# A change to a kernel

A Trainium2 kernel in raw Bass. Each change is traced through the code before it is run; then its result is given, and at the end why.

## The inputs

From the reference program:

~~~python
kernel_name = 'mk_gnn_preln_d4_gnn_r8_c3aec7'
~~~

The reference program's inputs, by name, type and shape:

~~~text
x: float32 [1250, 512]
src: int32 [20000]
dst: int32 [20000]
edge_type_2: int32 [20000]
node_vec1: float32 [1250, 1]
L0_gnn_f_w1: float32 [64, 16]
L0_gnn_f_b1: float32 [16]
L0_gnn_f_w2: float32 [16, 16]
L0_gnn_f_b2: float32 [16]
L0_gnn_s1_w: float32 [4, 16, 512]
L0_gnn_s1_b: float32 [4, 512]
L0_gnn_b1_w: float32 [4, 16, 512]
L0_gnn_b1_b: float32 [4, 512]
L0_gnn_wq: float32 [4, 512, 512]
L0_gnn_bq: float32 [4, 512]
L0_gnn_wk: float32 [4, 512, 512]
L0_gnn_bk: float32 [4, 512]
L0_gnn_wv: float32 [4, 512, 512]
L0_gnn_bv: float32 [4, 512]
L0_gnn_wo: float32 [4, 512, 512]
L0_gnn_bo: float32 [4, 512]
L0_gnn_s2_w: float32 [4, 16, 512]
L0_gnn_s2_b: float32 [4, 512]
L0_gnn_b2_w: float32 [4, 16, 512]
L0_gnn_b2_b: float32 [4, 512]
L0_gnn_m_w1: float32 [4, 512, 512]
L0_gnn_m_b1: float32 [4, 512]
L0_gnn_m_w2: float32 [4, 512, 512]
L0_gnn_m_b2: float32 [4, 512]
L1_gnn_wc: float32 [512, 512]
L1_gnn_wn: float32 [512, 512]
L1_gnn_bias: float32 [512]
L2_gnn_basis1: float32 [30, 512, 512]
L2_gnn_att1: float32 [2, 30]
L2_gnn_gate_w1: float32 [2, 512, 1]
L2_gnn_root1: float32 [512, 512]
L2_gnn_bias1: float32 [512]
L2_gnn_basis2: float32 [30, 512, 512]
L2_gnn_att2: float32 [2, 30]
L2_gnn_gate_w2: float32 [2, 512, 1]
L2_gnn_root2: float32 [512, 512]
L2_gnn_bias2: float32 [512]
L3_gnn_label: int32 [1]
L3_gnn_W1_l: float32 [512, 512]
L3_gnn_W1_r: float32 [512, 512]
L3_gnn_b1: float32 [512]
L3_gnn_W2_l: float32 [512, 512]
L3_gnn_W2_r: float32 [512, 512]
L3_gnn_b2: float32 [512]
~~~

## The kernel

This version passes the check below. Parts that the changes do not touch are left out, as marked.

~~~python
from contextlib import ExitStack
import numpy as np
import concourse.bass as bass
from concourse import mybir
F32, F32R, F16, BF16 = mybir.dt.float32, mybir.dt.float32r, mybir.dt.float16, mybir.dt.bfloat16
I32 = mybir.dt.int32
ALU, ACT, AX = mybir.AluOpType, mybir.ActivationFunctionType, mybir.AxisListType
N, D, E = 1250, 512, 20000
P = 125
T = N // P
KD = D // 128
HEADS, BLOCKS, BASES = 4, 4, 30
DH = D // HEADS
COND, FREQS = 16, 32
EC = E // P
BUCKETS = 2 * T
RUNS = 4
PLACE = T * N + 12
GROUP, STEPS = 512, 4
GROUPS = (E + BUCKETS * (GROUP - 1)) // GROUP
SLOTS = GROUPS * STEPS
QUARTER = 314
HALF = 2 * QUARTER
HALVES = (0, N - HALF)
COLS = ((0, 418), (418, 416), (834, 416))
WIDE = ((0, 512), (512, 512), (1024, 226))
# ... lines 27 to 33 stand in the diff
PARTS = {None: range(6), 0: range(0, 1), 1: range(1, 4), 2: range(4, 6), 3: range(2, 6)}
TILES_BEFORE = (4, 7)
POST_BANKS = (4, 5, 2, 6, 7)
EARLY, LATE = 18, 12
class Job:
    def __init__(self, slot, full, reuse, emptied):
        self.slot, self.full, self.reuse, self.emptied = slot, full, reuse, emptied
class Walk:
# ... lines 42 to 113 left out
        self.n, self.slot, self.kind, self.h, self.j, self.before = n, n % 2, kind, h, j, before
# ... lines 115 to 131 left out
def build(nc, a, out):
    stack = ExitStack()
    with stack:
        def sem(name):
            return stack.enter_context(nc.semaphore(name))
        def sb_in(ctx):
            return lambda name, shape, dt: ctx.enter_context(nc.sbuf_tensor(name, shape, dt))
# ... lines 139 to 144 left out
        yT = sb("yT", [128, KD, N], F32)
# ... lines 146 to 153 left out
        var = sb("var", [P, T], F32)
        rstd = sb("rstd", [P, T], F32)
        nmr = sb("nmr", [P, T], F32)
        mhalf = sb("mhalf", [P, T], F32)
# ... lines 158 to 164 left out
        ps = stack.enter_context(nc.psum_tensor("ps", [128, 8 * 512], F32))
        def in_banks(p, c0):
            return ps[0:p, c0:c0 + 1024].rearrange("p (b n) -> p b n", n=512)[:, :, 0:QUARTER]
        def in_quarters(rows):
            return rows.rearrange("p (b n) -> p b n", n=QUARTER)
        def lin_ps(job, parts, n, c0=0):
            return ps[0:parts, 3072 + 512 * job.slot + c0:3072 + 512 * job.slot + c0 + n]
        def post_ps(job, parts, n, c0=0):
            b = 512 * POST_BANKS[job.slot] + c0
            return ps[0:parts, b:b + n]
        def score_ps(slot):
            return in_banks(P, slot * 1024)
        o_ps = ps[:, 2048:3072]
        o_halves = in_banks(128, 2048)
        def scale_ps(t):
            return ps[0:P, (t % 2) * 1024:(t % 2) * 1024 + D]
        def turn_ps(t):
            return ps[:, (t % 2) * 1024 + 512:(t % 2) * 1024 + 1024].rearrange("p (k n) -> p k n", k=KD)
        lin_full = sem("lin_full")
        lin_empty = [sem(f"lin_empty{s}") for s in range(2)]
        consts_set = sem("consts_set")
        edges_in = sem("edges_in")
        payload_ready = sem("payload_ready")
# ... lines 188 to 194 stand in the diff
        onehot_used = sem("onehot_used")
        group_full = sem("group_full")
        run_ready = sem("run_ready")
        bucket_placed = sem("bucket_placed")
        places_ready = sem("places_ready")
        ct2_out = [sem(f"ct2_out{t}") for t in range(T // 2)]
        ct_ready = sem("ct_ready")
# ... lines 202 to 209 left out
        zexp_ready = sem("zexp_ready")
        var_ready = sem("var_ready")
        rstd_ready = sem("rstd_ready")
        norm_ready = sem("norm_ready")
        tile_var = sem("tile_var")
        tile_rstd = sem("tile_rstd")
        tile_norm = sem("tile_norm")
        xn_ready = sem("xn_ready")
        x0_ready = sem("x0_ready")
        scale_full = sem("scale_full")
        stage_in = sem("stage_in")
        cw_ready = sem("cw_ready")
        cond_hi = sem("cond_hi")
        scaled_ready = sem("scaled_ready")
        turn_full = sem("turn_full")
        turned_ready = sem("turned_ready")
# ... lines 226 to 240 left out
        cw_hi = sem("cw_hi")
# ... lines 242 to 245 left out
        def turned_counts(s):
            return prob[:].rearrange("p s n -> p (s n)").bitcast(F16)[:, (s % 3) * N:(s % 3 + 1) * N]
# ... lines 248 to 250 left out
        def per_node_rows(dt, half):
            return typed[:, half * (PLACE // 2):(half + 1) * (PLACE // 2)].bitcast(dt)[:, 0:T * N].rearrange("p (t n) -> p t n", n=N)
        ct, typed1, mneg = per_node_rows(F16, 0), per_node_rows(F16, 1), per_node_rows(BF16, 1)
        condS = sk("condS", [128, N + 2], F32R)
        ident16 = sk("ident16", [P, P], F16)
        fw2 = sk("fw2", [96, 128], F32)
        fb1 = sk("fb1", [96, 1], F32)
# ... lines 258 to 260 left out
        noise = yT[0:2 * FREQS, 0, :]
        turns = yT[0:2 * FREQS, 1, :]
        whole = yT[0:2 * FREQS, 2, :]
        emb = yT[0:2 * FREQS, 3, :]
        z = hidT[0:96, 0, 0:418]
        zexp = hidT[0:96, 1, 0:418]
        silu = hidT[0:96, 2, 0:418]
        adj = ExitStack()
        sa = sb_in(adj)
# ... lines 270 to 276 stand in the diff
        bk = sa("bk", [128, GROUPS + 1], F32)
# ... lines 278 to 284 stand in the diff
        slot_row = sa("slot_row", [P, EC], F32)
        slot_col = sa("slot_col", [P, EC], F32)
# ... lines 287 to 293 stand in the diff
        key = sa("key", [P, EC], F32)
        bucket_iota = sa("bucket_iota", [P, BUCKETS], F32)
        oh = sa("oh", [P, BUCKETS, EC], F32)[:]
        incl = big[0:P, 0:BUCKETS * EC].rearrange("p (b c) -> p b c", c=EC)
        bsum = sa("bsum", [P, EC], F32)
        cnt = sa("cnt", [P, BUCKETS], F32)
        tri = sa("tri", [P, P], F32)
        ones_sq = sa("ones_sq", [P, 128], F32)
        toti = sa("toti", [128, BUCKETS], I32)
        ngr = sa("ngr", [128, BUCKETS], F32)
        base = sa("base", [P, BUCKETS], F32)
        base2 = sa("base2", [P, BUCKETS], F32)
        pos = sa("pos", [P, EC], F32)
        posi = sa("posi", [P, EC], I32)
        ia = sa("ia", [P, EC], I32)
        ib = sa("ib", [P, EC], I32)
        ic = sa("ic", [P, EC], I32)
# ... lines 311 to 321 left out
        qk_hi = sl("qk_hi", [128, 2, 2, N], F32R)
        qk_lo = sl("qk_lo", [128, 2, 2, N], F32R)
        prob = sl("prob", [P, 3, HALF], F32)
        pacc = sl("pacc", [P, N], F32)
        oT = sl("oT", [128, N], F32)
        xn = pacc[:, 0:2 * D].rearrange("p (s d) -> p s d", d=D)
        y = prob[:].rearrange("p s n -> p (s n)")[:, 0:2 * D].rearrange("p (s d) -> p s d", d=D)
        skip_x_last = prob[:].rearrange("p s n -> p (s n)")[:, 2 * D:3 * D]
        cw = sl("cw", [128, 4, D], F32R)
        stage = oT[:, 0:2 * D].rearrange("p (a d) -> p a d", d=D)
# ... lines 332 to 346 left out
        py = so("py", [P, 2, D], F32)
# ... lines 348 to 396 left out
        def _(sp):
            for dst_, name in ((esrc, "src"), (edst, "dst"), (etyp, "edge_type_2")):
                sp.dma_start(dst_[:], a[name].rearrange("(p c) -> p c", c=EC)).then_inc(edges_in, 16)
# ... lines 400 to 408 left out
            sp.wait_ge(payload_ready, 1)
            sp.dma_start(stage, a["cw1"][0]).then_inc(stage_in, 16)
# ... lines 411 to 415 left out
            def load_second_matrices(i):
                sp.wait_ge(cw_ready, at(i, 2, 1))
                sp.dma_start(stage, a["cw2"][i]).then_inc(stage_in, 16)
# ... lines 419 to 428 left out
            sp.wait_ge(bucket_placed, GROUPS)
# ... lines 430 to 435 left out
            for i in range(BLOCKS):
# ... lines 437 to 439 left out
                sp.wait_ge(lin_full, g["v"][-1].full)
                load(0, "wo", i)
                sp.wait_ge(lin_full, g["proj"][HEADS - 1][-1].full)
# ... lines 443 to 457 left out
                sp.wait_ge(lin_full, g["out"][HEADS - 1][-1].full)
# ... lines 459 to 461 left out
                if i + 1 < BLOCKS:
                    sp.dma_start(stage, a["cw1"][i + 1]).then_inc(stage_in, 16)
                    basis_chunks(4, EARLY + 2)
                    sp.wait_ge(lin_full, g["up"][-1].full)
                    load(1, "wq", i + 1)
                    sp.wait_ge(lin_full, g["down"][0].full)
# ... lines 468 to 472 left out
                    sp.wait_ge(lin_full, g["down"][-1].full)
                    load(2, "wk", i + 1)
                else:
                    sp.wait_ge(turned_ready, 2 * BLOCKS * T)
# ... lines 477 to 488 left out
            for n, (chunk, _) in enumerate(MIX):
# ... lines 490 to 511 left out
        def _(pool):
            def drained_inc(s):
                nc.gpsimd.drain().then_inc(s, 1)
            nc.gpsimd.iota(bucket_iota[:], pattern=[[1, BUCKETS]], base=0, channel_multiplier=0,
                           allow_small_or_imprecise_dtypes=True)
            nc.gpsimd.memset(zero[:], 0.0)
            nc.gpsimd.memset(tri[:], 1.0)
            nc.gpsimd.memset(ones_sq[:], 1.0)
            nc.gpsimd.memset(ident[:], 0.0)
# ... lines 521 to 526 stand in the diff
            nc.gpsimd.iota(gi[:], pattern=[[1, GROUPS + 1]], base=0, channel_multiplier=0,
                           allow_small_or_imprecise_dtypes=True)
            nc.gpsimd.iota(col_iota[:], pattern=[[1, N]], base=1, channel_multiplier=0,
                           allow_small_or_imprecise_dtypes=True)
            for half in range(2):
                rows = slice(half * FREQS, (half + 1) * FREQS)
                nc.gpsimd.drain()
                nc.gpsimd.iota(freq[rows, :], pattern=[[0, 1]], base=1, channel_multiplier=1,
                               allow_small_or_imprecise_dtypes=True)
                nc.gpsimd.memset(quarter[rows, :], 0.25 * half)
            nc.gpsimd.drain()
            nc.gpsimd.affine_select(out=tri[:], in_=tri[:], compare_op=ALU.is_gt, fill=0.0, base=0,
                                    pattern=[[1, P]], channel_multiplier=-1)
            nc.gpsimd.affine_select(out=ident[:], in_=ident[:], compare_op=ALU.not_equal, fill=1.0, base=0,
# ... lines 541 to 564 stand in the diff
                mine = cw[:, 2 * ln:2 * ln + 2, :]
                nc.gpsimd.tensor_tensor(mine, stage, zcol[:].unsqueeze(1).to_broadcast([128, 2, D]), ALU.add)
                nc.gpsimd.drain()
                for rows in (slice(32, 64), slice(96, 128)):
                    nc.gpsimd.tensor_tensor(mine[rows], stage[rows], mine[rows].bitcast(F32), ALU.subtract)
                    nc.gpsimd.drain()
            def tile_powers(k):
                for t in range(T):
                    tile_power(k * T + t)
            for i in range(BLOCKS):
                for half in range(2):
# ... lines 576 to 582 left out
                    if half:
                        if i == BLOCKS - 1:
                            pool.wait_ge(xn_ready, at(i, 2 * T, 2 * T))
# ... lines 586 to 589 left out
                    pool.wait_ge(xn_ready, at(i, 2 * T, T))
# ... lines 591 to 599 left out
                    for h in range(HEADS):
                        for j in range(2 * T):
                            n = h * 2 * T + j
                            c0 = HALF * (j // T)
                            nn = HALVES[j // T] + HALF - c0
# ... lines 605 to 608 left out
                            if j % T == 0:
                                nc.gpsimd.tensor_tensor(pacc[:, c0:c0 + nn], prob[:, n % 3, p0:p0 + nn],
                                                        zcol[0:P, :].to_broadcast([P, nn]), ALU.add).then_inc(psum_done, 1)
# ... lines 612 to 616 left out
            def late_load(dst_, src_, job, signal):
                pool.wait_ge(post_full, job.full)
# ... lines 619 to 638 left out
        def _(dve):
# ... lines 640 to 655 left out
            V.tensor_tensor_scan(incl.rearrange("p b c -> p (b c)"), oh.rearrange("p b c -> p (b c)"),
                                 zero[0:P, :].to_broadcast([P, BUCKETS * EC]), 0.0, ALU.add, ALU.add)
            V.tensor_scalar(src1[:], esrc[:], 1.0, None, ALU.add)
            V.scalar_tensor_tensor(out=dst1[:], in0=bsum[:], scalar=-float(P), in1=key[:],
                                   op0=ALU.mult, op1=ALU.add)
            V.drain()
            V.tensor_copy(cnt[:, 0:1], incl[:, 0, EC - 1:EC])
            V.tensor_tensor(cnt[:, 1:], incl[:, 1:, EC - 1], incl[:, 0:BUCKETS - 1, EC - 1], ALU.subtract)
            V.drain().then_inc(ecount_ready, 1)
            V.tensor_scalar(dst1[:], dst1[:], 1.0, None, ALU.add)
            dve.wait_ge(lin_full, jt.full)
            V.tensor_scalar(toti[:], lin_ps(jt, 128, BUCKETS), float(GROUP - 1), None,
                            ALU.add).then_inc(lin_empty[jt.slot], 1)
            V.tensor_copy(base[:], lin_ps(jb, P, BUCKETS)).then_inc(lin_empty[jb.slot], 1)
# ... lines 670 to 674 left out
            V.tensor_tensor_scan(egr[:], ngr[:], zero[:].to_broadcast([128, BUCKETS]), 0.0, ALU.add, ALU.add)
# ... lines 676 to 678 left out
            V.scalar_tensor_tensor(out=base[:], in0=base2[:], scalar=float(GROUP), in1=base[:],
                                   op0=ALU.mult, op1=ALU.add)
            V.drain()
            V.tensor_tensor(base[:, 1:], base[:, 1:], incl[:, 0:BUCKETS - 1, EC - 1], ALU.subtract)
            V.drain()
            V.tensor_tensor(incl, incl, base[:].unsqueeze(2).to_broadcast([P, BUCKETS, EC]), ALU.add)
            V.drain()
            V.tensor_tensor(incl, incl, oh, ALU.mult)
            V.drain()
            V.tensor_reduce(pos[:], incl.rearrange("p b c -> p c b"), AX.X, ALU.add)
            V.drain()
            V.tensor_scalar(posi[:], pos[:], -1.0, None, ALU.add)
            V.drain()
            V.tensor_scalar(ia[:], posi[:], 9, 2, ALU.logical_shift_right, ALU.logical_shift_left)
# ... lines 693 to 699 stand in the diff
            V.drain().then_inc(payload_ready, 1)
            def first_phases():
                dve.wait_ge(phase_ready, 16)
                dve.wait_ge(pre_in, 176)
                V.tensor_scalar(turns, noise, freq[:], 1.0 / 16.0, ALU.mult, ALU.mult)
                V.drain()
                V.tensor_scalar(turns, turns, quarter[:], None, ALU.add)
# ... lines 707 to 711 left out
            def first_statistics(t):
# ... lines 713 to 716 left out
                if t == T - 1:
                    V.drain()
                    V.tensor_scalar(var[:], mv[:, :, 1], EPS, None, ALU.add).then_inc(var_ready, 1)
            def first_shifts():
                dve.wait_ge(rstd_ready, 1)
                V.scalar_tensor_tensor(out=nmr[:], in0=mv[:, :, 0], scalar=-1.0, in1=rstd[:],
                                       op0=ALU.mult, op1=ALU.mult).then_inc(norm_ready, 1)
            def matrices_low(signal, count):
                dve.wait_ge(signal, count)
                for rows in (slice(32, 64), slice(96, 128)):
                    V.tensor_tensor(cw[rows, 0:2, :], stage[rows], cw[rows, 0:2, :].bitcast(F32), ALU.subtract)
                V.drain().then_inc(cw_ready, 1)
            def finish_silu():
                dve.wait_ge(zexp_ready, 1)
                V.tensor_scalar(zexp, zexp, 1.0, None, ALU.add)
                V.drain()
                V.reciprocal(zexp, zexp)
                V.drain()
                V.tensor_tensor(silu, z, zexp, ALU.mult)
# ... lines 736 to 738 left out
            cj = [walk.take() for _ in range(3)]
            def cond_low(n):
                (c0, nn), job = COLS[n], cj[n]
                dve.wait_ge(cond_hi, n + 1)
                V.scalar_tensor_tensor(out=condS[64:128, c0:c0 + nn],
                                       in0=ps[64:128, 3072 + 512 * job.slot:3072 + 512 * job.slot + nn],
                                       scalar=fb2[64:128, :], in1=condS[64:128, c0:c0 + nn].bitcast(F32),
                                       op0=ALU.add, op1=ALU.subtract).then_inc(lin_empty[job.slot], 1)
            def tile_statistics(t):
# ... lines 748 to 752 left out
                V.tensor_scalar(var[:, t:t + 1], mv[:, t, 1:2], EPS, None, ALU.add).then_inc(tile_var, 1)
            def tile_shift(k, t):
                dve.wait_ge(tile_rstd, k * T + t + 1)
                V.scalar_tensor_tensor(out=nmr[:, t:t + 1], in0=mv[:, t, 0:1], scalar=-1.0, in1=rstd[:, t:t + 1],
                                       op0=ALU.mult, op1=ALU.mult).then_inc(tile_norm, 1)
            def tile_scale(k, t):
                n = k * T + t
                dve.wait_ge(scale_full, n + 1)
                dve.wait_ge(xn_ready, n + 1)
                if t >= 2:
                    dve.wait_ge(turn_full, n - 1)
                V.scalar_tensor_tensor(out=y[:, t % 2, :], in0=scale_ps(t), scalar=1.0, in1=xn[:, t % 2, :],
                                       op0=ALU.add, op1=ALU.mult).then_inc(scaled_ready, 1)
# ... lines 766 to 777 left out
            def add_v(g, t):
                job = g["v"][t]
                dve.wait_ge(lin_full, job.full)
                V.tensor_tensor(vrow[:, t, :], lin_ps(job, P, D), brow[:, 0, :], ALU.add).then_inc(lin_empty[job.slot], 1)
            def first_norm_step(n):
                if n < T:
                    dve.wait_ge(x0_ready, n + 1)
# ... lines 785 to 793 left out
            V.memset(condS[:, N:N + 2].bitcast(F32), 0.0)
            first_phases()
            for c in range(EC):
                if c >= 4:
                    dve.wait_ge(edge_placed, c - 3)
                V.tensor_scalar(slot_hot[:, c % 4, 0, :], col_iota[0:P, 0:SLOTS], slot_col[:, c:c + 1], src1[:, c:c + 1],
                                ALU.is_equal, ALU.mult)
                V.tensor_scalar(slot_hot[:, c % 4, 1, :], col_iota[0:P, 0:SLOTS], slot_col[:, c:c + 1], dst1[:, c:c + 1],
                                ALU.is_equal, ALU.mult).then_inc(slot_hot_ready, 1)
                n, rest = divmod(c - NORM_AT, NORM_EVERY)
                if rest == 0 and n >= 0:
                    first_norm_step(n)
                t, rest = divmod(c - STATS_AT, 2)
                if rest == 0 and 0 <= t < T:
                    first_statistics(t)
                if c == LOW_AT:
                    matrices_low(cw_hi, 1)
                if c == SILU_AT:
                    finish_silu()
                if c == SHIFTS_AT:
                    first_shifts()
                if c in COND_LOW_AT:
                    cond_low(COND_LOW_AT.index(c))
            V.tensor_tensor(gcmp[:], egr[:].unsqueeze(1).to_broadcast([128, GROUPS + 1, BUCKETS]),
                            gi[:].unsqueeze(2).to_broadcast([128, GROUPS + 1, BUCKETS]), ALU.is_le)
            V.drain()
            V.tensor_reduce(bk[:], gcmp[:], AX.X, ALU.add)
            V.drain()
            V.tensor_scalar(bk[:], bk[:], float(BUCKETS - 1), None, ALU.min)
            V.drain()
            V.tensor_tensor(same[:], bk[:, 0:GROUPS], bk[:, 1:GROUPS + 1], ALU.is_equal)
            V.tensor_scalar(placef[:], bk[:, 0:GROUPS], float(T), float(PLACE - T * N), ALU.is_ge, ALU.mult)
            V.drain()
            V.scalar_tensor_tensor(out=placef[:], in0=bk[:, 0:GROUPS], scalar=float(N), in1=placef[:],
                                   op0=ALU.mult, op1=ALU.add)
# ... lines 829 to 836 stand in the diff
            V.tensor_copy(ident_r[:, 0:P], ident[0:P, 0:P])
            V.memset(two_rows[0:1, :].bitcast(F32), 1.0)
            V.memset(two_rows[32:33, :].bitcast(F32), 1.0)
            V.drain().then_inc(blk_done, 1)
            for g in range(GROUPS):
                if g >= 2:
                    dve.wait_ge(onehot_used, STEPS * (g - 1))
                V.tensor_tensor(onehot_dst[:, g % 2, :, :], col_iota[:, 0:P].unsqueeze(1).to_broadcast([128, STEPS, P]),
                                es[:, 1, g * STEPS:(g + 1) * STEPS].unsqueeze(2).to_broadcast([128, STEPS, P]), ALU.is_equal)
                if g:
                    if g >= 3:
                        dve.wait_ge(group_full, g - 2)
                    V.tensor_scalar(carry[:, g % 2, :], ident16[:], same[0:P, g - 1:g], None, ALU.mult).then_inc(carry_ready, 1)
                for j in range(STEPS):
# ... lines 851 to 853 left out
                    V.tensor_scalar(onehot_src[:, n % 4, :], col_iota[:], es[:, 0, n:n + 1], None, ALU.is_equal).then_inc(onehot_ready, 1)
            def add_counts(t):
                if t == 0:
                    dve.wait_ge(bucket_placed, GROUPS)
                V.tensor_tensor(ct[:, t, :], ct[:, t, :], typed1[:, t, :], ALU.add).then_inc(ct_ready, 1)
            def mask_row(s):
# ... lines 860 to 862 left out
                V.tensor_scalar(mneg[:, s, :], turned_counts(s), 0.0, -BIG, ALU.is_equal, ALU.mult).then_inc(mneg_ready, 1)
            for i in range(BLOCKS):
# ... lines 865 to 870 left out
                def low_part(h, n):
                    job = g["proj"][h][n]
                    which, (c0, nn) = n // 3, COLS[n % 3]
                    dve.wait_ge(hi_ready, at(i, 6 * HEADS, 6 * h + n + 1))
                    V.scalar_tensor_tensor(out=qk_lo[:, h % 2, which, c0:c0 + nn], in0=lin_ps(job, 128, nn),
                                           scalar=bcol[:, which, h:h + 1],
                                           in1=qk_hi[:, h % 2, which, c0:c0 + nn].bitcast(F32),
                                           op0=ALU.add, op1=ALU.subtract).then_inc(lin_empty[job.slot], 1)
                def masked_max(h, j):
# ... lines 880 to 882 left out
                    V.tensor_tensor_reduce(out=score_ps(s.slot), in0=score_ps(s.slot), in1=in_quarters(mneg[:, t, c0:c0 + HALF]),
                                           scale=1.0, scalar=-BIG, op0=ALU.add, op1=ALU.max,
# ... lines 885 to 922 left out
                def add_out(h, t):
                    job = g["out"][h][t]
                    dve.wait_ge(lin_full, job.full)
                    V.scalar_tensor_tensor(out=x[:, t, :], in0=lin_ps(job, P, D), scalar=rden[:, t:t + 1],
                                           in1=x[:, t, :], op0=ALU.mult, op1=ALU.add).then_inc(lin_empty[job.slot], 1)
# ... lines 928 to 939 left out
                for h in range(HEADS):
                    if h == 1:
                        dve.wait_ge(xbias_done, i + 1)
                    for job in g["mrow"][h][-2:]:
                        dve.wait_ge(lin_empty[job.slot], job.emptied)
                    for j in range(2 * T):
                        n = h * 2 * T + j
                        t, c0, nn = j % T, HALVES[j // T], HALF
# ... lines 948 to 951 left out
                        V.scalar_tensor_tensor(out=prob[:, n % 3, 0:nn], in0=prob[:, n % 3, 0:nn], scalar=BIG,
                                               in1=ct[:, t, c0:c0 + nn], op0=ALU.min, op1=ALU.mult).then_inc(prob_ready, 1)
# ... lines 954 to 961 left out
                    dve.wait_ge(lin_full, job.full)
                    V.tensor_scalar(rden[:], lin_ps(job, P, T), 1.0e-30, None, ALU.max).then_inc(lin_empty[job.slot], 1)
# ... lines 964 to 968 left out
                def mix_lite(b0, b1):
                    for b in range(b0, b1):
                        u = i * BASES + b
                        dve.wait_ge(lite_in[u % 4], 16 * (u // 4 + 1))
                        for r in range(2):
                            scale = att_w[:, r, b:b + 1]
# ... lines 975 to 991 left out
                def add_down(t):
                    job = g["down"][t]
                    dve.wait_ge(lin_full, job.full)
                    V.tensor_tensor(x[:, t, :], x[:, t, :], lin_ps(job, P, D), ALU.add).then_inc(lin_empty[job.slot], 1)
# ... lines 996 to 1009 left out
            def mix(n):
                for _ in range(n):
# ... lines 1012 to 1018 left out
                    for r in relations:
                        acc = mixed[1][r][:, k, :]
                        scale = att_w[:, r, b:b + 1]
# ... lines 1022 to 1048 left out
            def add_to(rows, t, job, scale=None):
                dve.wait_ge(post_full, job.full)
# ... lines 1051 to 1054 left out
            def gate_logits(layer, t):
# ... lines 1056 to 1058 left out
                for r in range(2):
                    V.tensor_tensor_reduce(out=ps[0:P, 0:D], in0=py[:, t % 2, :], in1=gate_row[layer][:, r, :],
                                           scale=1.0, scalar=0.0, op0=ALU.mult, op1=ALU.add,
# ... lines 1062 to 1093 left out
            for r in range(2):
                split_rows(g["msg", 0, r], lambda t: gate[:, t, r:r + 1], 1, None if r else one_relation)
                for t, job in enumerate(g["agg", 0, r]):
                    if r == 0:
                        dve.wait_ge(post_full, job.full)
# ... lines 1099 to 1108 left out
            for r in range(2):
# ... lines 1110 to 1112 left out
                for t, job in enumerate(g["agg", 1, r]):
# ... lines 1114 to 1122 left out
            for t in range(T):
                job = g["mean3", 0][t]
                dve.wait_ge(post_full, job.full)
                V.scalar_tensor_tensor(out=agg[:, t, :], in0=post_ps(job, P, D), scalar=per_in[:, t:t + 1],
                                       in1=brow[:, 0, :], op0=ALU.mult, op1=ALU.add).then_inc(post_empty[job.slot], 1)
# ... lines 1128 to 1138 left out
                V.drain().then_inc(tile_ready, 1)
        @block.scalar
        def _(act):
            A = nc.scalar
            walk = Walk()
            walk.take(), walk.take()
            hj = [walk.take() for _ in range(3)]
            cj = [walk.take() for _ in range(3)]
# ... lines 1147 to 1188 stand in the diff
                             ACT.Copy).then_inc(bucket_placed, 1)
            def copy_turned(s):
                act.wait_ge(crow_ps_full, s + 1)
                if s >= 3:
                    act.wait_ge(crow_out[s % 3], 16 * (s // 3))
                    act.wait_ge(mneg_ready, s - 2)
                src_ps = o_ps[0:P, :].bitcast(F16)
                for t0, nt in ((0, 8), (8, T - 8)):
                    last = A.activation(turned_counts(s)[:, t0 * P:(t0 + nt) * P].rearrange("p (t n) -> p t n", n=P),
                                        src_ps[:, t0 * 128:t0 * 128 + nt * (P + 1)].rearrange("p (t n) -> p t n", n=P + 1)[:, :, 0:P],
                                        ACT.Copy, accum_out=edges_out[:, s, t0 // 8:t0 // 8 + 1])
                last.then_inc(crow_copied, 1)
            for i in range(BLOCKS):
                g = plan_block(walk, i == 0)
                act.wait_ge(blkc_in, at(i, 32, 32))
                def high_part(h, n):
                    job = g["proj"][h][n]
                    which, (c0, nn) = n // 3, COLS[n % 3]
                    act.wait_ge(lin_full, job.full)
                    A.activation(qk_hi[:, h % 2, which, c0:c0 + nn], lin_ps(job, 128, nn), ACT.Identity,
                                 bias=bcol[:, which, h:h + 1]).then_inc(hi_ready, 1)
# ... lines 1210 to 1212 left out
                def max_row(h):
                    for n, job in enumerate(g["mrow"][h]):
                        t0, t1 = 4 * n, min(4 * n + 4, T)
                        act.wait_ge(lin_full, job.full)
                        A.activation(shift[:, t0 * P:t1 * P].rearrange("o (t n) -> o t n", n=P),
                                     lin_ps(job, P, (t1 - t0) * (P + 1)).rearrange("o (t n) -> o t n", n=P + 1)[:, :, 0:P],
                                     ACT.Copy).then_inc(lin_empty[job.slot], 1)
                def copy_o(h, half):
# ... lines 1221 to 1223 left out
                    if h and half == 0:
                        act.wait_ge(lin_full, g["out"][h - 1][-1].full)
                    if half:
                        act.wait_ge(o_copied, at(i, 2 * HEADS, 2 * h + 1))
                    A.activation(in_quarters(oT[:, HALVES[half]:HALVES[half] + HALF]), o_halves, ACT.Copy).then_inc(o_copied, 1)
                if i == 0:
                    act.wait_ge(bucket_placed, GROUPS)
                high_parts(0)
                A.activation(bias_r[:], brow[:, 2, :], ACT.Copy).then_inc(bias_hi, 1)
# ... lines 1233 to 1242 left out
                for h in range(HEADS):
                    for j in range(2 * T):
                        n = h * 2 * T + j
                        act.wait_ge(shifted, at(i, EXPS, n + 1))
                        A.activation(prob[:, n % 3, :], prob[:, n % 3, :], ACT.Exp, scale=DH ** -0.5).then_inc(exp_done, 1)
# ... lines 1248 to 1260 left out
                for n, job in enumerate(g["up"]):
                    k, (c0, nn) = n % KD, COLS[n // KD]
                    act.wait_ge(lin_full, job.full)
                    A.activation(hidT[:, k, c0:c0 + nn], lin_ps(job, 128, nn), ACT.Relu,
                                 bias=bcol[:, 2, k:k + 1]).then_inc(lin_empty[job.slot], 1)
                    if i == 0 and n < T:
                        A.activation(junk, ct[:, n, :], ACT.Copy, accum_out=per_in[:, n:n + 1])
                        A.drain().then_inc(edges_counted, 1)
                    if n == 5 and i + 1 < BLOCKS:
                        act.wait_ge(stage_in, at(i, 32, 48))
                        A.activation(cw[:, 0:2, :], stage, ACT.Copy).then_inc(cw_hi, 1)
# ... lines 1272 to 1274 left out
            def row(stream, t, src_, func, ready, first):
# ... lines 1276 to 1281 left out
                if stream in POST_NORM:
                    A.activation(py[:, t % 2, :], src_[:, t, :], func, bias=nmr[:, t:t + 1],
                                 scale=rstd[:, t:t + 1]).then_inc(row_ready, 1)
                else:
                    A.activation(py[:, t % 2, :], src_[:, t, :], func).then_inc(row_ready, 1)
            def copy_row(stream, t, to):
                act.wait_ge(rows_turned, T * stream + t + 1)
                A.activation(to[:, :, t * P:(t + 1) * P], turn_ps(t)[:, :, 0:P], ACT.Copy).then_inc(rows_copied, 1)
            converted = []
            def convert_counts(counts, gathers, t):
                n = len(converted)
                if n >= 2:
                    act.wait_ge(post_full, converted[n - 2].full)
                A.activation(counts_r[:, n % 2, :, :], counts[:, :, t * P:(t + 1) * P], ACT.Copy).then_inc(counts_ready, 1)
                converted.append(gathers[t])
            def high_parts_and_counts(jobs, counts, gathers, scale=None, rows=None, signal=None):
                for t, job in enumerate(jobs):
                    act.wait_ge(post_full, job.full)
                    A.activation(pieces[:, 0, t, :], post_ps(job, P, D), ACT.Copy,
                                 scale=1.0 if scale is None else scale(t)).then_inc(first_piece, 1)
# ... lines 1302 to 1315 left out
            def gate_power(layer):
                act.wait_ge(gate_read, T * (layer + 1))
                A.activation(gate[:].rearrange("p t r -> p (t r)"), gate[:].rearrange("p t r -> p (t r)"), ACT.Exp, scale=-1.0)
                A.drain().then_inc(gate_exp, 1)
# ... lines 1320 to 1331 left out
            high_parts_and_counts(g["msg", 0, 1], ct2, g["agg", 0, 1], lambda t: gate[:, t, 1:2],
                                  rows=(TURN2, agg, ACT.Relu, agg_ready, 0, hidT))
            gate_power(1)
            high_parts_and_counts(g["msg", 1, 0], ct, g["agg", 1, 0], lambda t: gate[:, t, 0:1])
            high_parts_and_counts(g["msg", 1, 1], ct2, g["agg", 1, 1], lambda t: gate[:, t, 1:2],
                                  rows=(NORM3, x, ACT.Relu, *normed(NORM3), yT))
# ... lines 1338 to 1341 left out
        def _(pe):
            mm = nc.tensor.matmul
            walk = Walk()
            def reuse(job):
                if job.reuse is not None:
                    pe.wait_ge(lin_empty[job.slot], job.reuse)
# ... lines 1348 to 1350 left out
            mm(lin_ps(jb, P, BUCKETS), tri[:], cnt[:], start=True, stop=True).then_inc(lin_full, 1)
            mm(lin_ps(jt, 128, BUCKETS), ones_sq[:], cnt[:], start=True, stop=True).then_inc(lin_full, 1)
            hj = [walk.take() for _ in range(3)]
            cj = [walk.take() for _ in range(3)]
            first = plan_block(walk, True)
            def row_product(job, lhs, t, weight):
                reuse(job)
                for k in range(KD):
                    last = mm(lin_ps(job, P, D), lhs[:, k, t * P:(t + 1) * P], weight[:, k, :],
                              start=(k == 0), stop=(k == KD - 1))
                last.then_inc(lin_full, 1)
            def norm_scale(k, t):
                ln = k % 2
                mm(scale_ps(t), condS[:, t * P:(t + 1) * P], cw[:, 2 * ln, :], start=True, stop=True).then_inc(scale_full, 1)
            def norm_turn(k, t):
                ln, n = k % 2, k * T + t
                pe.wait_ge(scaled_ready, n + 1)
                if t >= 2:
                    pe.wait_ge(turned_ready, n - 1)
                for c in range(KD):
                    o = turn_ps(t)[:, c, 0:P + 1]
                    mm(o, cw[:, 2 * ln + 1, c * 128:(c + 1) * 128], condS[:, t * P:(t + 1) * P + 1],
                       start=True, stop=False)
                    last = mm(o[:, 0:P], y[:, t % 2, c * 128:(c + 1) * 128], ident[0:P, 0:P], start=False, stop=True)
                last.then_inc(turn_full, 1)
            def first_norm_step(n):
                if n == 0:
                    pe.wait_ge(cw_ready, 1)
                    for job in cj[-2:]:
                        pe.wait_ge(lin_empty[job.slot], job.emptied)
                if 3 <= n < T + 3:
                    norm_turn(0, n - 3)
                if 1 <= n <= T:
                    norm_scale(0, n - 1)
                if 4 <= n < T + 4:
                    t = n - 4
                    if t == 0:
                        pe.wait_ge(w_in[0], 16)
# ... lines 1389 to 1397 stand in the diff
                    pe.wait_ge(emb_ready, 2)
                    for k, job in enumerate(hj):
                        reuse(job)
                        mm(lin_ps(job, 96, 418), fw1[:], emb[:, 416 * k:416 * k + 418], start=True, stop=True).then_inc(lin_full, 1)
                if c in COND_AT:
                    pe.wait_ge(silu_ready, 1)
                    k = COND_AT.index(c)
                    (c0, nn), job, rows = COLS[k], cj[k], slice(32 * k, 32 * k + COND)
                    reuse(job)
                    mm(lin_ps(job, 128, nn), fw2[rows, :], silu[rows, c0 - 416 * k:c0 - 416 * k + nn],
                       start=True, stop=True).then_inc(lin_full, 1)
# ... lines 1409 to 1414 stand in the diff
                    pe.wait_ge(bucket_placed, g - 1)
                for j in range(STEPS):
                    n = g * STEPS + j
                    pe.wait_ge(onehot_ready, n + 1)
                    for c0, nn in WIDE:
                        last = mm(ps[0:P, (g % 2) * 1536 + c0:(g % 2) * 1536 + c0 + nn], onehot_dst[:, g % 2, j, :],
                                  onehot_src[:, n % 4, c0:c0 + nn], start=(j == 0), stop=(g == 0 and j == STEPS - 1))
                    last.then_inc(onehot_used, 1)
                if g:
                    pe.wait_ge(carry_ready, g)
# ... lines 1425 to 1431 stand in the diff
                if s:
                    pe.wait_ge(crow_copied, s)
                dst_ps = o_ps[0:P, :].bitcast(F16)
                for t in range(T):
                    if s == 0:
                        pe.wait_ge(ct_ready, t + 1)
                    c0 = t * (P + 1) if t < 8 else 1024 + (t - 8) * (P + 1)
                    last = nc.tensor.transpose(dst_ps[:, c0:c0 + P], ct[:, t, s * P:(s + 1) * P], ident16[:])
                last.then_inc(crow_ps_full, 1)
            def col_product(job, lhs, chunk, weight, m):
                c0, nn = COLS[chunk]
                reuse(job)
                for k in range(KD):
                    last = mm(lin_ps(job, 128, nn), weight[:, k, m * 128:(m + 1) * 128], lhs[:, k, c0:c0 + nn],
                              start=(k == 0), stop=(k == KD - 1))
                last.then_inc(lin_full, 1)
            def norm_tiles(k, update, product):
                for t in range(T + 3):
# ... lines 1450 to 1457 left out
                    if t == T - 1:
                        pe.wait_ge(turned_ready, k * T + TILES_BEFORE[0])
                        product(0)
                    if t == T:
                        pe.wait_ge(turned_ready, k * T + TILES_BEFORE[1])
                        product(1)
                pe.wait_ge(turned_ready, (k + 1) * T)
            def first_products(i, g):
                def product(n):
                    if n == 0:
                        pe.wait_ge(w_in[1], at(i, 32, 16))
                    col_product(g["proj"][0][n], yT, n, w[1], 0)
# ... lines 1470 to 1479 left out
            for i in range(BLOCKS):
# ... lines 1481 to 1486 left out
                def projected(h):
                    for job in g["proj"][h][-2:]:
                        pe.wait_ge(lin_empty[job.slot], job.emptied)
# ... lines 1490 to 1505 left out
                def exp_scores(h, j):
# ... lines 1507 to 1509 left out
                    rows = slice(t * P, (t + 1) * P)
# ... lines 1511 to 1529 left out
                def max_row(h):
                    pe.wait_ge(neg_max_ready, at(i, HEADS, h + 1))
                    for n, job in enumerate(g["mrow"][h]):
# ... lines 1533 to 1537 left out
                        last.then_inc(lin_full, 1)
# ... lines 1539 to 1564 left out
                for job in g["v"][-2:]:
                    pe.wait_ge(lin_empty[job.slot], job.emptied)
                def attended(h, t):
                    job = g["out"][h][t]
                    reuse(job)
                    mm(lin_ps(job, P, D), oT[:, t * P:(t + 1) * P], w[0][:, h, :], start=True, stop=True).then_inc(lin_full, 1)
                for h in range(HEADS):
# ... lines 1572 to 1598 left out
                    last.then_inc(lin_full, 1)
# ... lines 1600 to 1609 left out
                for job in g["up"][-2:]:
                    pe.wait_ge(lin_empty[job.slot], job.emptied)
                pe.wait_ge(w_in[2], at(i, 32, 32))
                pe.wait_ge(bias_made, i + 1)
                def down(t):
# ... lines 1615 to 1620 left out
                    last.then_inc(lin_full, 1)
# ... lines 1622 to 1630 left out
            def post_reuse(job):
                if job.reuse is not None:
                    pe.wait_ge(post_empty[job.slot], job.reuse)
                elif job.slot >= 3:
                    for before in blocks[-1]["down"][-2:]:
                        pe.wait_ge(lin_empty[before.slot], before.emptied)
# ... lines 1637 to 1747 left out
~~~

## The check

Each version is built for the chip and then run in the instruction-level simulator with its race detector on. The run must end, and the outputs must be finite and agree with the reference within bounds. A version can fail by a data race, a semaphore race, a deadlock, NaN or inf, wrong values, a read of memory that it has not written, or a refusal by the build. The simulator fills memory that was never written with NaN and refuses most reads of bytes that still belong to an earlier tile. The race detector takes semaphore waits and drains, with what follows from them, as order. Queue order serves between TensorE's matmuls and transposes, except in the row-tile case below; on another engine it does not order a compute instruction's write after an earlier compute instruction's read, whatever the distance. It also counts as data races, when nothing orders them, two engines on one PSUM bank and 32-partition quadrant, reads included; two matmuls from different row tiles of one tiling mode into one bank and quadrant; and two Pool instructions in which different Q7 cores both read or both write the same 16 partitions, the cores being counted from each operand's start partition. A wait on an engine's compute instruction covers its earlier compute instructions. Most reads of SBUF or PSUM bytes last written under another tensor's name are refused, padding included.

## Change 1, to the kernel above

~~~diff
--- before.py
+++ after.py
@@ -27,7 +27,7 @@
 EPS = 1e-5
 BIG = 1.0e30
 STATS_AT, POWERS_AT, SHIFTS_AT = 2, 25, 27
-LOW_AT, HIDDEN_AT, SILU_AT = 14, 10, 25
+MATRICES_AT, LOW_AT, HIDDEN_AT, SILU_AT = 8, 12, 8, 22
 COND_AT, COND_LOW_AT = (30, 35, 40), (34, 39, 44)
 NORM_AT, NORM_EVERY = 46, 8
 TAKE_AT = (2, 4, 6, 8)
@@ -188,7 +188,9 @@
         ecount_ready = sem("ecount_ready")
         tri_done = sem("tri_done")
         slot_hot_ready = sem("slot_hot_ready")
-        row_hot_ready = sem("row_hot_ready")
+        row_step_ready = sem("row_step_ready")
+        steps_copied = sem("steps_copied")
+        steps_taken = sem("steps_taken")
         edge_placed = sem("edge_placed")
         carry_ready = sem("carry_ready")
         onehot_ready = sem("onehot_ready")
@@ -270,7 +272,7 @@
         onehot_src = sa("onehot_src", [128, 4, N], F16)
         onehot_dst = sa("onehot_dst", [128, 2, STEPS, P], F16)
         col_iota = sa("col_iota", [128, N], F16)
-        run = sa("run", [P, RUNS, N], F16)
+        run = sa("run", [128, RUNS, N], F16)
         carry = sa("carry", [P, 2, P], F16)
         es = sa("es", [128, 2, SLOTS], F32)
         gi = sa("gi", [128, GROUPS + 1], F32)
@@ -278,7 +280,9 @@
         same = sa("same", [128, GROUPS], F32)
         placef = sa("placef", [128, GROUPS], F32)
         placei = sa("placei", [128, GROUPS], I32)
-        row_hot = sa("row_hot", [P, 4, 128], F16)
+        row_step = sa("row_step", [P, 4, 128], F16)
+        unstep = sa("unstep", [128, 128], F32)
+        steps = sa("steps", [128, 2 * SLOTS], F32)
         slot_hot = sa("slot_hot", [P, 4, 2, SLOTS], F16)
         src1 = sa("src1", [P, EC], F32)
         dst1 = sa("dst1", [P, EC], F32)
@@ -287,7 +291,7 @@
         zero = sa("zero", [128, 1], F32)
         egr = sa("egr", [128, BUCKETS], F32)
         fw1 = sa("fw1", [2 * FREQS, 96], F32)
-        gcmp = sa("gcmp", [128, GROUPS + 1, BUCKETS], F32)
+        gcmp = run[:].rearrange("p r n -> p (r n)").bitcast(F32)[:, 0:(GROUPS + 1) * BUCKETS].rearrange("p (g b) -> p g b", b=BUCKETS)
         esrc = sa("esrc", [P, EC], I32)
         edst = sa("edst", [P, EC], I32)
         etyp = sa("etyp", [P, EC], I32)
@@ -521,6 +525,7 @@
             nc.gpsimd.memset(fw1[:], 0.0)
             nc.gpsimd.memset(fb1[:], 0.0)
             nc.gpsimd.memset(ident16[:], 0.0)
+            nc.gpsimd.memset(unstep[:], 0.0)
             nc.gpsimd.memset(mhalf[:], -0.5)
             nc.gpsimd.memset(ones_f[:], 1.0)
             nc.gpsimd.memset(zcol[:], 0.0)
@@ -541,24 +546,20 @@
                                     pattern=[[-1, 128]], channel_multiplier=1)
             nc.gpsimd.affine_select(out=ident16[:], in_=ident16[:], compare_op=ALU.not_equal, fill=1.0, base=0,
                                     pattern=[[-1, P]], channel_multiplier=1)
+            for base_, value in ((0, 0.5), (1, -0.5), (-127, 0.5)):
+                nc.gpsimd.affine_select(out=unstep[:], in_=unstep[:], compare_op=ALU.not_equal, fill=value, base=base_,
+                                        pattern=[[-1, 128]], channel_multiplier=1)
+                nc.gpsimd.drain()
             drained_inc(consts_set)
-            pool.wait_ge(payload_ready, 1)
             def tile_power(n):
                 t = n % T
                 pool.wait_ge(tile_var, n + 1)
                 nc.gpsimd.tensor_tensor(rstd[:, t:t + 1], var[:, t:t + 1], mhalf[:, t:t + 1], ALU.pow).then_inc(tile_rstd, 1)
-            for c in range(EC):
-                if c >= 4:
-                    pool.wait_ge(edge_placed, c - 3)
-                nc.gpsimd.tensor_scalar(row_hot[:, c % 4, :], col_iota[0:P, 0:128], slot_row[:, c:c + 1], None,
-                                        ALU.is_equal).then_inc(row_hot_ready, 1)
-                if c == POWERS_AT:
-                    pool.wait_ge(var_ready, 1)
-                    nc.gpsimd.tensor_tensor(rstd[:], var[:], mhalf[:], ALU.pow).then_inc(rstd_ready, 1)
-                    nc.gpsimd.drain()
-                t = (c - NORM_AT - 3) // NORM_EVERY
-                if (c - NORM_AT - 3) % NORM_EVERY == 0 and 0 <= t < T:
-                    tile_power(t)
+            pool.wait_ge(var_ready, 1)
+            nc.gpsimd.tensor_tensor(rstd[:], var[:], mhalf[:], ALU.pow).then_inc(rstd_ready, 1)
+            nc.gpsimd.drain()
+            for t in range(T):
+                tile_power(t)
             nc.gpsimd.drain()
             def stack_matrices(ln, loads):
                 pool.wait_ge(stage_in, loads)
@@ -693,7 +694,7 @@
             V.tensor_scalar(ib[:], posi[:], 2, 127, ALU.logical_shift_right, ALU.bitwise_and)
             V.tensor_scalar(ic[:], posi[:], 3, None, ALU.bitwise_and)
             V.drain()
-            V.tensor_scalar(slot_row[:], ib[:], 1.0, None, ALU.add)
+            V.tensor_scalar(slot_row[:], ib[:], -1.0, -0.5, ALU.mult, ALU.add)
             V.tensor_tensor(slot_col[:], ia[:], ic[:], ALU.add)
             V.drain()
             V.tensor_scalar(slot_col[:], slot_col[:], 1.0, None, ALU.add)
@@ -829,8 +830,8 @@
             V.drain()
             V.tensor_copy(placei[:], placef[:])
             V.drain().then_inc(places_ready, 1)
-            dve.wait_ge(edge_placed, EC)
-            V.tensor_copy(es[:].rearrange("p a s -> p (a s)"), o_ps[:, 0:2 * SLOTS])
+            dve.wait_ge(steps_taken, 1)
+            V.tensor_copy(es[:].rearrange("p a s -> p (a s)"), o_ps[:, 512:512 + 2 * SLOTS])
             V.memset(two_rows[:].bitcast(F32), 0.0)
             V.memset(ident_r[:].bitcast(F32), 0.0)
             V.drain()
@@ -1147,42 +1148,62 @@
             act.wait_ge(consts_set, 1)
             A.activation(typed[:].bitcast(F32), zcol[0:P, :].to_broadcast([P, PLACE]), ACT.Copy)
             A.drain()
+            def scaled(k, t):
+                act.wait_ge(tile_norm, k * T + t + 1)
+                if t >= 2:
+                    act.wait_ge(scaled_ready, k * T + t - 1)
+                A.activation(xn[:, t % 2, :], x[:, t, :], ACT.Identity, bias=nmr[:, t:t + 1],
+                             scale=rstd[:, t:t + 1]).then_inc(xn_ready, 1)
+            def turned(k, t):
+                act.wait_ge(turn_full, k * T + t + 1)
+                A.activation(yT[:, :, t * P:(t + 1) * P], turn_ps(t)[:, :, 0:P], ACT.Copy).then_inc(turned_ready, 1)
+            def norm(k):
+                for t in range(T + 1):
+                    if t < T:
+                        scaled(k, t)
+                    if t:
+                        turned(k, t - 1)
             act.wait_ge(emb_ready, 1)
             A.activation(emb, turns, ACT.Sin, scale=6.2831850)
             A.drain().then_inc(emb_ready, 1)
-            act.wait_ge(stage_in, 16)
-            A.activation(cw[:, 0:2, :], stage, ACT.Copy).then_inc(cw_hi, 1)
-            for k, job in enumerate(hj):
-                rows = slice(32 * k, 32 * k + 32)
-                act.wait_ge(lin_full, job.full)
-                A.activation(z[rows, :], lin_ps(job, 96, 418)[rows, :], ACT.Identity, bias=fb1[rows, :]).then_inc(lin_empty[job.slot], 1)
-            A.drain()
-            A.activation(zexp, z, ACT.Exp, scale=-1.0).then_inc(zexp_ready, 1)
-            act.wait_ge(norm_ready, 1)
-            for t in range(T):
-                if t in (2, 5, 8):
-                    (c0, nn), job = COLS[t // 3], cj[t // 3]
+            for c in range(EC):
+                if c == 0:
+                    act.wait_ge(payload_ready, 1)
+                if c >= 4:
+                    act.wait_ge(edge_placed, c - 3)
+                A.activation(row_step[:, c % 4, :], col_iota[0:P, 0:128], ACT.Sign, bias=slot_row[:, c:c + 1]).then_inc(row_step_ready, 1)
+                if c == MATRICES_AT:
+                    act.wait_ge(stage_in, 16)
+                    A.activation(cw[:, 0:2, :], stage, ACT.Copy).then_inc(cw_hi, 1)
+                if c == HIDDEN_AT + 1:
+                    for k, job in enumerate(hj):
+                        rows = slice(32 * k, 32 * k + 32)
+                        act.wait_ge(lin_full, job.full)
+                        A.activation(z[rows, :], lin_ps(job, 96, 418)[rows, :], ACT.Identity, bias=fb1[rows, :]).then_inc(lin_empty[job.slot], 1)
+                    A.drain()
+                    A.activation(zexp, z, ACT.Exp, scale=-1.0).then_inc(zexp_ready, 1)
+                t, rest = divmod(c - SHIFTS_AT - 1, 2)
+                if rest == 0 and 0 <= t < T:
+                    if t == 0:
+                        act.wait_ge(norm_ready, 1)
+                    A.activation(x[:, t, :], x[:, t, :], ACT.Relu, bias=nmr[:, t:t + 1], scale=rstd[:, t:t + 1]).then_inc(x0_ready, 1)
+                if c - 2 in COND_AT:
+                    (c0, nn), job = COLS[COND_AT.index(c - 2)], cj[COND_AT.index(c - 2)]
                     act.wait_ge(lin_full, job.full)
                     A.activation(condS[:, c0:c0 + nn], lin_ps(job, 128, nn), ACT.Identity, bias=fb2[:]).then_inc(cond_hi, 1)
-                A.activation(x[:, t, :], x[:, t, :], ACT.Relu, bias=nmr[:, t:t + 1], scale=rstd[:, t:t + 1]).then_inc(x0_ready, 1)
-            def norm(k):
-                for t in range(T + 1):
-                    if t < T:
-                        act.wait_ge(tile_norm, k * T + t + 1)
-                        if t >= 2:
-                            act.wait_ge(scaled_ready, k * T + t - 1)
-                        A.activation(xn[:, t % 2, :], x[:, t, :], ACT.Identity, bias=nmr[:, t:t + 1],
-                                     scale=rstd[:, t:t + 1]).then_inc(xn_ready, 1)
-                    if t:
-                        act.wait_ge(turn_full, k * T + t)
-                        A.activation(yT[:, :, (t - 1) * P:t * P], turn_ps(t - 1)[:, :, 0:P], ACT.Copy).then_inc(turned_ready, 1)
-            norm(0)
+                n, rest = divmod(c - NORM_AT - 1, NORM_EVERY)
+                if rest == 0 and 1 <= n <= T:
+                    scaled(0, n - 1)
+                if rest == 0 and 3 <= n < T + 3:
+                    turned(0, n - 3)
+            act.wait_ge(edge_placed, EC)
+            A.activation(steps[:], o_ps[:, 0:2 * SLOTS], ACT.Copy).then_inc(steps_copied, 1)
             for g in range(GROUPS):
                 if g == 0:
                     act.wait_ge(places_ready, 1)
                 place = act.value_load(placei[0:1, g:g + 1], min_val=0, max_val=PLACE + (T - 1) * N)
                 act.wait_ge(*((group_full, g) if g else (onehot_used, STEPS)))
-                A.activation(run[:, g % RUNS, :], ps[0:P, (g % 2) * 1536:(g % 2) * 1536 + N], ACT.Copy).then_inc(run_ready, 1)
+                A.activation(run[0:P, g % RUNS, :], ps[0:P, (g % 2) * 1536:(g % 2) * 1536 + N], ACT.Copy).then_inc(run_ready, 1)
                 if g:
                     A.drain()
                 A.activation(typed[:].bitcast(F16)[:, bass.ds(place, N)], ps[0:P, (g % 2) * 1536:(g % 2) * 1536 + N],
@@ -1389,9 +1410,9 @@
                     pe.wait_ge(turned_ready, t + 1)
                     row_product(first["v"][t], yT, t, w[0])
             for c in range(EC):
-                pe.wait_ge(row_hot_ready, c + 1)
+                pe.wait_ge(row_step_ready, c + 1)
                 pe.wait_ge(slot_hot_ready, c + 1)
-                mm(o_ps[:, 0:2 * SLOTS], row_hot[:, c % 4, :], slot_hot[:, c % 4, :, :].rearrange("p a s -> p (a s)"),
+                mm(o_ps[:, 0:2 * SLOTS], row_step[:, c % 4, :], slot_hot[:, c % 4, :, :].rearrange("p a s -> p (a s)"),
                    start=(c == 0), stop=(c == EC - 1)).then_inc(edge_placed, 1)
                 if c == HIDDEN_AT:
                     pe.wait_ge(pre_in, 176)
@@ -1409,6 +1430,8 @@
                 n, rest = divmod(c - NORM_AT, NORM_EVERY)
                 if rest == 0 and n >= 0:
                     first_norm_step(n)
+            pe.wait_ge(steps_copied, 1)
+            mm(o_ps[:, 512:512 + 2 * SLOTS], unstep[:], steps[:], start=True, stop=True).then_inc(steps_taken, 1)
             pe.wait_ge(turned_ready, T)
             for g in range(GROUPS):
                 if g >= 2:
@@ -1425,7 +1448,7 @@
                     pe.wait_ge(run_ready, g)
                     for c0, nn in WIDE:
                         last = mm(ps[0:P, (g % 2) * 1536 + c0:(g % 2) * 1536 + c0 + nn], carry[:, g % 2, :],
-                                  run[:, (g - 1) % RUNS, c0:c0 + nn], start=False, stop=True)
+                                  run[0:P, (g - 1) % RUNS, c0:c0 + nn], start=False, stop=True)
                     last.then_inc(group_full, 1)
             pe.wait_ge(bucket_placed, GROUPS)
             def turn_counts(s):
~~~

### Trace

1. Hunks in order:
- Constants: `MATRICES_AT` = 8 is new; `LOW_AT` 14→12, `HIDDEN_AT` 10→8, `SILU_AT` 25→22.
- Semaphores: `row_hot_ready` becomes `row_step_ready`; `steps_copied` and `steps_taken` are added.
- `run` grows to 128 rows. `row_step`, `unstep` and `steps` are declared, and `gcmp` becomes an fp32 view of `run`.
- Pool: memset and three selects on `unstep`. The per-chunk loop and the `payload_ready` wait go.
- DVE: `slot_row` = -ib-0.5; `es` is read from bank 5 after `steps_taken`.
- ACT: a 160-trip loop makes `row_step` and carries the early work, then copies `steps`.
- PE: multiplies by `row_step`, then by `unstep` into bank 5; carry reads `run[0:P]`.

2. Algebra. `col_iota[m]` = m+1, so Sign sees m - ib + 0.5, never zero: +1 for m≥ib, -1 below. Let V_r be the sum over edges of row r. Then steps[r]-steps[r-1] = 2V_r. For row 0, steps[0] = V_0-(total-V_0) and steps[127] = total, so half their sum is V_0. The select expression is base + k - m. Base 0 fills k=m with 0.5, base 1 fills k=m-1 with -0.5, and base -127 fills only k=127, m=0 with 0.5. With out[m] = Σ_k unstep[k,m]·steps[k], this is exactly the inverse.

3. Precision? Payloads are integers up to 1250, exact in fp16, and ±1 is exact. A slot column has at most 128 edges, so a sum stays below 160,000, exact in fp32. Halving and subtracting also stay exact. `is_equal` against `es` later sees the same integers.

4. Shapes. GROUPS = 30220//512 = 59, SLOTS = 236, 2·SLOTS = 472. `o_ps[:, 0:472]` is bank 4 and `o_ps[:, 512:984]` is bank 5, each inside 2 KiB. The stationary operand has 128 columns, so all 128 output rows are written before ACT copies them. Both operands of the `unstep` product are fp32, the same form as `tri`/`cnt`. Sign takes a [P,1] fp32 bias, a form ScalarE accepts.

5. Pool and `unstep`. The memset precedes the existing `nc.gpsimd.drain()` ahead of the selects, and each select is followed by a drain. Every operand starts at partition 0. Does PE know that it is finished? `consts_set` comes after the drains, ACT waits for it, and PE waits for `steps_copied` from ACT. The chain is complete.

6. Removed Pool waits. `payload_ready` guarded `slot_row`; ACT now has `act.wait_ge(payload_ready, 1)` at c=0, and DVE drained before incrementing it. `edge_placed` guarded slot reuse; ACT waits for c-3, so c=4 waits for 1, c=80 for 77 and c=159 for 156. Each covers the product of c-4. Pool's `rstd` write waits for `var_ready`, and DVE's first write to `var` after that follows its `rstd_ready` wait. `tile_power(t)` overwrites a column ACT's Relu reads. It waits for `tile_var`, and DVE produced that only after `x0_ready` t+1.

7. Deadlock near c=8..12? PE stops at c=8 on the third hidden job, which needs ACT to empty the first. ACT reaches c=9 needing `edge_placed` 6, already met, since mm 8 was issued before the hidden jobs. ACT at 8 waits for `stage_in`, loaded after `payload_ready`. DVE at 12 waits for `cw_hi`, which ACT gives at 8. DVE at 22 waits for `zexp_ready`, given at ACT 9. No cycle forms.

8. Middle trips. The last statistic is at DVE c=20, Pool answers with `rstd_ready`, DVE shifts at 27 and ACT waits for `norm_ready` at 28. Relu t falls at 28+2t, so the tenth is at 46. PE needs `silu_ready` at 30, after DVE 22. ACT takes cond at 32, 37 and 42 after PE 30, 35 and 40; DVE takes the low part at 34, 39 and 44. The third cond job at PE 40 reuses the first's slot, which DVE empties at 34.

9. Norm steps. PE runs step n at 46+8n; ACT runs its at 47+8n. `scaled(0, n-1)` needs tile_norm n. Lines inside DVE's `first_norm_step` are left out. With the scale for t=n-1 or t=n-2 placed in step n, each need resolves from work that PE and ACT reach without passing c=47+8n. `turned(0, n-3)` needs PE's `norm_turn(0, n-3)` in PE step n, whose row_step is already issued. PE's `row_product` at step n needs `turned_ready` n-3, given by ACT step n-1. The last `turned` is n=12, c=143, below 160. All ten `scaled` and ten `turned` occur.

10. Tail. ACT waits for `edge_placed` 160, copies bank 4 and increments `steps_copied`; PE then writes bank 5; DVE copies it after `steps_taken`. Group 1 overwrites columns 1536..2785, banks 3 to 5. Could it meet those reads? PE already holds `steps_copied`, and its `onehot_ready` 5 comes from DVE after the `es` copy. Bank 3 is covered by `turned_ready` T.

11. `gcmp` over `run`. It needs 60·20 = 1200 fp32 words of 2500. DVE writes and reads it, drains, then increments `places_ready`; ACT waits for that before its first `run` write. PE reads only rows 0:P, which ACT wrote, all N columns. The name is the same throughout.

12. Space and overlay. 512+1888 bytes arrive and 4800 leave. The `sa` tensors from `onehot_src` to `fw1` total about 38,304 bytes. Lines 311 to 321, which fix how `sl` lies over `sa`, are left out. If it does lie over it, `qk_hi` plus `qk_lo` are 40,000 bytes, so the live ones stay below `prob`, `pacc` and `cw`. Later `sa` tensors are finished at `payload_ready`, which SP and ACT wait for, and Pool follows through `var_ready`.

13. ACT neighbours. The drain between `z` and Exp is kept. `x` is reread by `scaled` only after `tile_norm`, which follows `x0_ready`. `turned` first writes `yT` at c=71, after `emb` was consumed at PE 8, whose `lin_full` ACT waited for.

14. Weighing: no fault was found in the printed lines. The riskiest new access is the bank 4 to bank 5 round trip ahead of group 1, closed by `pe.wait_ge(steps_copied, 1)` and `dve.wait_ge(steps_taken, 1)`. The residual doubt is in the omitted DVE norm lines and the overlay. The forecast is a pass.

Verdict before the run: it passes the check (chance of passing: 87 in 100).

### Result

The version passed the check.

## Why change 1 passed

A near version produced NaN or inf:

~~~text
NonfiniteError: dt.float32@prob_set:[[1884, 125], [1, 628]]_acted has 78500 nonfinite elements, 100%
~~~

From that version to this one:

~~~diff
--- before.py
+++ after.py
@@ -547,5 +547,5 @@
             nc.gpsimd.affine_select(out=ident16[:], in_=ident16[:], compare_op=ALU.not_equal, fill=1.0, base=0,
                                     pattern=[[-1, P]], channel_multiplier=1)
-            for base_, value in ((0, 0.5), (-1, -0.5), (-127, 0.5)):
+            for base_, value in ((0, 0.5), (1, -0.5), (-127, 0.5)):
                 nc.gpsimd.affine_select(out=unstep[:], in_=unstep[:], compare_op=ALU.not_equal, fill=value, base=base_,
                                         pattern=[[-1, 128]], channel_multiplier=1)
~~~

The easiest place to break is the recovery of slots from the step sums. With `ACT.Sign`, `steps[r]` holds the rows up to r minus the rows after it. So V_r = 0.5·`steps[r]` − 0.5·`steps[r-1]`, and V_0 = 0.5·`steps[0]` + 0.5·`steps[127]`. The select fills where base + k − m is 0, so `(1, -0.5)` puts −0.5 at k = m−1, as the stationary operand of `unstep[:], steps[:]` needs. `(-127, 0.5)` supplies the wrap for row 0.

The near version differs only in `(-1, -0.5)`, which puts −0.5 at k = m+1. Output rows 1 to 126 then become −V of the next row, row 0 becomes half the column total minus V_1, and row 127 becomes half the column total. Ids in `col_iota` start at 1, so rows 1 to 126 match nothing in `ALU.is_equal` and nearly every edge is lost. The message reports 78,500 nonfinite elements, which is 125·628: one whole `prob` tile after an activation, likely `ACT.Exp`. The way from missing edges to nonfinite scores runs partly through lines left out, so that link is likely, not shown. The rule is algebra in the code: `unstep` must be the transposed inverse of the sign steps.

The trace in hindsight. The forecast was right. Step 2 decided it: it derived k = m−1 for base 1 and the wrap at k = 127, m = 0, and the first of these is exactly the entry the near version gets wrong; its wrap is the same. Steps 3 and 4 support it: values below 160,000, 59 groups, 472 columns in banks 4 and 5. Step 9 rested on omitted lines of DVE's `first_norm_step`, step 6 partly on the same lines, and step 12 on the omitted overlay. The pass settles, for the simulator, that the interleaved loops end and that the overlay brings no refused read or race; a run on the chip is not run.

To carry over. When a one-hot product is replaced by sign steps and a difference matrix, write out the matrix entries from the select's base and multiplier, apply the stationary operand's transpose, and check a middle row and both end rows.
